# Three-product float32r split of the attention output projection for batches 0 to 5

A Trainium2 kernel in raw Bass, reviewed for correctness before it was run.

## The reference

~~~python
import numpy as np
import jax
import jax.numpy as jnp
def _softmax(x, axis=-1):
    return jax.nn.softmax(x, axis=axis)
def _gelu(x):
    return jax.nn.gelu(x, approximate=True)
def _silu(x):
    return jax.nn.silu(x)
def _sigmoid(x):
    return jax.nn.sigmoid(x)
def _layernorm(x, axis=-1, eps=1e-05):
    m = jnp.mean(x, axis=axis, keepdims=True)
    v = jnp.var(x, axis=axis, keepdims=True)
    return (x - m) / jnp.sqrt(v + eps)
def _scatter_add(tgt, idx, src, axis=0):
    return tgt.at[idx].add(src)
def _segment_sum(src, seg, n):
    return jax.ops.segment_sum(src, seg, n)
kernel_name = 'mk_xattn_ffn_d1_seqx_r4_c909bc'
def setup_inputs(seed: int=0):
    np.random.seed(seed)
    _w = jnp.asarray
    def _rec_inputs():
        import jax
        import jax.numpy as jnp
        _rk = jax.random.key(seed)
        x = 7.22e-05 + 1 * jax.random.normal(jax.random.fold_in(_rk, 1), (8, 256, 512), jnp.float32)
        _lenS = 256 - jax.random.randint(jax.random.fold_in(_rk, 7), (8,), 0, max(1, 256 // 4) + 1, jnp.int32)
        _lenS2 = 256 - jax.random.randint(jax.random.fold_in(_rk, 8), (8,), 0, max(1, 256 // 4) + 1, jnp.int32)
        _ctx_2048P = jax.random.normal(jax.random.fold_in(_rk, 11), (8, 16, 512), jnp.float32)
        _ctx_2048c = jax.random.dirichlet(jax.random.fold_in(_rk, 511), 0.3 * jnp.ones((16,), jnp.float32), (8, 256))
        _ctx_2048t = jnp.einsum('bsk,bkd->bsd', _ctx_2048c, _ctx_2048P)
        _ctx_2048t = _ctx_2048t * jax.lax.rsqrt(jnp.mean(jnp.square(_ctx_2048t)) + 1e-12) * 0.953939
        ctx_2048 = 4.13588e-05 + 0.999923 * (_ctx_2048t + 0.3 * jax.random.normal(jax.random.fold_in(_rk, 611), (8, 256, 512), jnp.float32))
        return (x, ctx_2048)
    x, ctx_2048 = _rec_inputs()
    def _L0_xattn_setup():
        import jax, jax.numpy as jnp
        import numpy as np
        N_HEADS = 16
        K_CH = 256 // N_HEADS
        SCALE = 1.0 / np.sqrt(K_CH)
        key = jax.random.key(seed)
        ks = jax.random.split(key, 10)
        B, C, T = (4, 256, 512)
        Cout = 256
        xavier = lambda k, o, i: jax.random.uniform(k, (o, i), jnp.float32, -1.0, 1.0) * np.sqrt(6.0 / (o + i))
        return {'x': jax.random.normal(ks[0], (B, C, T), jnp.float32), 'c': jax.random.normal(ks[1], (B, C, T), jnp.float32), 'Wq': xavier(ks[2], C, C), 'bq': jnp.zeros((C,), jnp.float32), 'Wk': xavier(ks[3], C, C), 'bk': jnp.zeros((C,), jnp.float32), 'Wv': xavier(ks[4], C, C), 'bv': jnp.zeros((C,), jnp.float32), 'Wo': xavier(ks[5], Cout, C), 'bo': jnp.zeros((Cout,), jnp.float32)}
    _L0_xattn_all = _L0_xattn_setup()
    _L0_xattn_in = {k: v for k, v in _L0_xattn_all.items() if k in ('Wq', 'bq', 'Wk', 'bk', 'Wv', 'bv', 'Wo', 'bo')}
    del _L0_xattn_all
    def _L0_ffn_setup():
        import jax, jax.numpy as jnp
        import numpy as np
        B, S, D = (4, 512, 512)
        E, F, K = (8, 256, 2)
        SF = 256
        EPS = 1e-06
        def _rmsnorm(x, w, eps=EPS):
            var = jnp.mean(x * x, axis=-1, keepdims=True)
            return x * jax.lax.rsqrt(var + eps) * w
        key = jax.random.key(seed)
        ks = jax.random.split(key, 9)
        g = lambda k, shape, scale: jax.random.normal(k, shape, jnp.float32) * scale
        return {'x': g(ks[0], (B, S, D), 1.0), 'rms_weight': jnp.ones((D,), jnp.float32), 'router_w': g(ks[1], (D, E), 0.02), 'w_gate': g(ks[2], (E, D, F), 0.02), 'w_up': g(ks[3], (E, D, F), 0.02), 'w_down': g(ks[4], (E, F, D), 0.02), 'sw_gate': g(ks[5], (D, SF), 0.02), 'sw_up': g(ks[6], (D, SF), 0.02), 'sw_down': g(ks[7], (SF, D), 0.02)}
    _L0_ffn_all = _L0_ffn_setup()
    _L0_ffn_in = {k: v for k, v in _L0_ffn_all.items() if k in ('rms_weight', 'router_w', 'w_gate', 'w_up', 'w_down', 'sw_gate', 'sw_up', 'sw_down')}
    del _L0_ffn_all
    return {'x': x, 'ctx_2048': ctx_2048, 'L0_xattn_Wq': _L0_xattn_in['Wq'], 'L0_xattn_bq': _L0_xattn_in['bq'], 'L0_xattn_Wk': _L0_xattn_in['Wk'], 'L0_xattn_bk': _L0_xattn_in['bk'], 'L0_xattn_Wv': _L0_xattn_in['Wv'], 'L0_xattn_bv': _L0_xattn_in['bv'], 'L0_xattn_Wo': _L0_xattn_in['Wo'], 'L0_xattn_bo': _L0_xattn_in['bo'], 'L0_ffn_rms_weight': _L0_ffn_in['rms_weight'], 'L0_ffn_router_w': _L0_ffn_in['router_w'], 'L0_ffn_w_gate': _L0_ffn_in['w_gate'], 'L0_ffn_w_up': _L0_ffn_in['w_up'], 'L0_ffn_w_down': _L0_ffn_in['w_down'], 'L0_ffn_sw_gate': _L0_ffn_in['sw_gate'], 'L0_ffn_sw_up': _L0_ffn_in['sw_up'], 'L0_ffn_sw_down': _L0_ffn_in['sw_down']}
def reference(x, ctx_2048, L0_xattn_Wq, L0_xattn_bq, L0_xattn_Wk, L0_xattn_bk, L0_xattn_Wv, L0_xattn_bv, L0_xattn_Wo, L0_xattn_bo, L0_ffn_rms_weight, L0_ffn_router_w, L0_ffn_w_gate, L0_ffn_w_up, L0_ffn_w_down, L0_ffn_sw_gate, L0_ffn_sw_up, L0_ffn_sw_down):
    import jax
    import jax.numpy as jnp
    def _L0_xattn_ref(x, c, Wq, bq, Wk, bk, Wv, bv, Wo, bo):
        import jax, jax.numpy as jnp
        import numpy as np
        N_HEADS = 16
        K_CH = 256 // N_HEADS
        SCALE = 1.0 / np.sqrt(K_CH)
        B, C, T = x.shape
        H, K = (N_HEADS, K_CH)
        q = jnp.einsum('oc,bct->bot', Wq, x) + bq[None, :, None]
        k = jnp.einsum('oc,bct->bot', Wk, c) + bk[None, :, None]
        v = jnp.einsum('oc,bct->bot', Wv, c) + bv[None, :, None]
        q = q.reshape(B, H, K, T)
        k = k.reshape(B, H, K, -1)
        v = v.reshape(B, H, K, -1)
        scores = jnp.einsum('bhkt,bhks->bhts', q, k) * SCALE
        p = jax.nn.softmax(scores, axis=-1)
        out = jnp.einsum('bhts,bhks->bhkt', p, v)
        out = out.reshape(B, H * K, T)
        return jnp.einsum('oc,bct->bot', Wo, out) + bo[None, :, None]
    def _L0_ffn_ref(x, rms_weight, router_w, w_gate, w_up, w_down, sw_gate, sw_up, sw_down):
        import jax, jax.numpy as jnp
        import numpy as np
        B, S, D = (4, 512, 512)
        E, F, K = (8, 256, 2)
        SF = 256
        EPS = 1e-06
        def _rmsnorm(x, w, eps=EPS):
            var = jnp.mean(x * x, axis=-1, keepdims=True)
            return x * jax.lax.rsqrt(var + eps) * w
        b, s, d = x.shape
        e = router_w.shape[1]
        h = _rmsnorm(x, rms_weight)
        ht = h.reshape(-1, d)
        t = ht.shape[0]
        logits = ht @ router_w
        probs = jax.nn.softmax(logits, axis=-1)
        topv, topi = jax.lax.top_k(probs, K)
        topv = topv / jnp.sum(topv, axis=-1, keepdims=True)
        w_dense = jnp.zeros((t, e), ht.dtype).at[jnp.arange(t)[:, None], topi].set(topv)
        g = jnp.einsum('td,edf->tef', ht, w_gate)
        u = jnp.einsum('td,edf->tef', ht, w_up)
        eo = jnp.einsum('tef,efd->ted', jax.nn.silu(g) * u, w_down)
        moe = jnp.einsum('te,ted->td', w_dense, eo)
        sh = jax.nn.silu(ht @ sw_gate) * (ht @ sw_up) @ sw_down
        return (moe + sh).reshape(b, s, d)
    x = x + _L0_xattn_ref(_layernorm(x, axis=-1), ctx_2048, L0_xattn_Wq, L0_xattn_bq, L0_xattn_Wk, L0_xattn_bk, L0_xattn_Wv, L0_xattn_bv, L0_xattn_Wo, L0_xattn_bo)
    x = x + _L0_ffn_ref(_layernorm(x, axis=-1), L0_ffn_rms_weight, L0_ffn_router_w, L0_ffn_w_gate, L0_ffn_w_up, L0_ffn_w_down, L0_ffn_sw_gate, L0_ffn_sw_up, L0_ffn_sw_down)
    return x
_drawn_inputs = setup_inputs
def setup_inputs(seed=0):
    import zlib
    import numpy as np
    out = dict(_drawn_inputs(seed))
    spreads = {'L0_xattn_bq': (0.0, 0.1),
     'L0_xattn_bk': (0.0, 0.8),
     'L0_xattn_bv': (0.0, 0.1),
     'L0_xattn_bo': (0.0, 0.1),
     'L0_ffn_rms_weight': (1.0, 0.6)}
    factors = {}
    for name, (base, spread) in spreads.items():
        noise = np.random.default_rng([zlib.crc32(name.encode()), seed]).standard_normal(out[name].shape)
        drawn = base * np.exp(spread * noise) if base else spread * noise
        out[name] = jnp.asarray(drawn.astype(out[name].dtype))
    for name, factor in factors.items():
        out[name] = (out[name] * factor).astype(out[name].dtype)
    return out
~~~

## The kernel before

This version passed the check below.

Parts that the change does not touch are left out, as marked.

~~~python
from contextlib import ExitStack
import concourse.bass as bass
from concourse import mybir
ALU = mybir.AluOpType
ACT = mybir.ActivationFunctionType
BF16 = mybir.dt.bfloat16
F32 = mybir.dt.float32
F32R = mybir.dt.float32r
I32 = mybir.dt.int32
AX_X = mybir.AxisListType.X
P = 128
B, C, T = 8, 256, 512
KCH = 16
SCALE = float(KCH) ** -0.5
HALVES = 2 * B
HH = 8
CT = C // P
TT = T // P
GH = 4
UNITS = HH * TT
STEPS = UNITS // GH
NEWTON = 3
GROUPS2 = HH // GH
HALF_UNITS = UNITS // GROUPS2
FILL = 384
MAXBUF = 3
STBUF = 3
TILES = 2
PAIRS = HH // TILES
HALFP = P // TILES
PARTS = 2
PRODUCTS = 3
SROWS = KCH * PRODUCTS
FIRST = 3
NBUF = 4
LN_EPS, RMS_EPS = 1e-5, 1e-6
E, F, D = 8, 256, T
FT, DT = F // P, D // P
NTILE = B * C // P
TOPK = 2
BLOCKS = NTILE * TOPK + E - 1
GT = 4
GROUPS = NTILE // GT
STORED = 8
YCUT = 2
DY = D // YCUT
def xattn_ffn_kernel(nc, x, ctxt, wqkv_t, wo_t, bias_cols, rms_w, router_t, gate_up, down,
# ... lines 48 to 50 left out
    parts_dram = nc.dram_tensor("parts_dram", [NBUF, 2, PARTS, P, T], F32, kind="Internal").ap()
    den_dram = nc.dram_tensor("den_dram", [HH, T], F32, kind="Internal").ap()
    rec_dram = nc.dram_tensor("rec_dram", [HH, T], F32, kind="Internal").ap()
    num_dram = nc.dram_tensor("num_dram", [HH // GH, GH, KCH, T], F32, kind="Internal").ap()
    h_rows = nc.dram_tensor("h_rows", [NTILE * P + P, D], F32, kind="Internal").ap()
    out_t = [out[0:NTILE * P, :].rearrange("(n p) t -> n p t", p=P) for out in outs]
    rows_dram = nc.dram_tensor("rows_dram", [NBUF, PARTS, HH * TT, P], F32, kind="Internal").ap()
    with ExitStack() as outer:
        def sem(name):
            return outer.enter_context(nc.semaphore(name))
        def sb(name, shape, dt=F32, stack=outer):
            return stack.enter_context(nc.sbuf_tensor(name, shape, dt))
        x_sb = sb("x_sb", [P, B * CT, T])
        ident = sb("ident", [P, P])
        zeros = sb("zeros", [P, D])
        stats = sb("stats", [P, B * CT, 6])
        mv = sb("mv", [P, B * CT, 2])
        rstd = sb("rstd", [P, B * CT])
        rs_a = sb("rs_a", [P, B * CT])
        rs_b = sb("rs_b", [P, B * CT])
        rs_c = sb("rs_c", [P, B * CT])
        rstd2 = sb("rstd2", [P, B * CT])
        with ExitStack() as same_place:
            pv_raw = sb("pv_raw", [P, 2, HH // GH, T], F32, same_place)
        act_parts = sb("act_parts", [P, 2 * HH // GH * T], F32R)
        attn = sb("attn", [P, 2, CT, T])
        recip = sb("recip", [P, T])
        den = sb("den", [P, HH * T // P])
        bo_all = sb("bo_all", [P, CT])
        bias = sb("bias", [P, 4, CT])
        bqk, bo_col, bv_col = bias[:, 0:2, :], bias[:, 2, :], bias[:, 3, :]
        w_o = sb("w_o", [P, CT, C])
        warm = sb("warm", [P, 1])
        with ExitStack() as same_place:
            sh_gu = sb("sh_gu", [P, DT, 2 * F], F32, same_place)
        c_high = sb("c_high", [P, 2, CT, T], F32R)
        with ExitStack() as same_place:
            sh_dn = sb("sh_dn", [P, FT, D], F32, same_place)
        xn_high = sb("xn_high", [P, CT, T], F32R)
        w_rt = sb("w_rt", [P, DT, E])
        rms_bc = sb("rms_bc", [P, D])
        front_loaded = sem("front_loaded")
        shared_loaded = sem("shared_loaded")
        with ExitStack() as same_place:
            rows_or_down = sb("rows_or_down", [P, NTILE * D], F32, same_place)
        stacks = sb("stacks", [P, NTILE * D], F32R)
        with ExitStack() as same_place:
            early = sb("early", [P, NTILE * D], F32, same_place)
        down_high = sb("down_high", [P, NTILE * D], F32R)
        front_ps = outer.enter_context(nc.psum_tensor("front_ps", [P, 3, T], F32))
        tr_ps = front_ps[:, 0:2, :]
# ... lines 102 to 106 left out
        h_stored = sem("h_stored")
        h_turned = sem("h_turned")
        ht_ready = sem("ht_ready")
        lg_ready = sem("lg_ready")
        attn_ctx = ExitStack()
        def asb(name, shape, dt=F32):
            return sb(name, shape, dt, attn_ctx)
        def aps(name, shape, dt=F32):
            return attn_ctx.enter_context(nc.psum_tensor(name, shape, dt))
        STACK = PAIRS * T
        taken = {"early": 0}
        def piece(size):
            low = taken["early"]
            taken["early"] = low + size
            return early[:, low:low + size]
        def stack(name, i):
            if i < 2:
                low = STACK * (i + 2 * (name == "k_stack"))
                return stacks[:, low:low + STACK].rearrange("p (h t) -> p h t", t=T)
            return asb(f"{name}{i}", [P, PAIRS, T], F32R)
        q_stack = [stack("q_stack", i) for i in range(NBUF)]
        k_stack = [stack("k_stack", i) for i in range(NBUF)]
        c_sb = piece(2 * CT * T).rearrange("p (i o t) -> p i o t", i=2, t=T)
        xn = piece(CT * T).rearrange("p (o t) -> p o t", t=T)
        c_low = down_high[:, 0:2 * CT * T].rearrange("p (i o t) -> p i o t", i=2, t=T)
        xn_low = down_high[:, 2 * CT * T:3 * CT * T].rearrange("p (o t) -> p o t", t=T)
        qk32 = piece(2 * T).rearrange("p (i t) -> p i t", t=T)
        parts = piece(2 * PARTS * T).bitcast(F32R).rearrange("p (i s t) -> p i s t", i=2, t=T)
        v_t = [piece(TT * HH * 32).rearrange("p (s h k) -> p s h k", s=TT, k=32) for i in range(2)]
        v_t += [asb(f"v_t{i}", [P, TT, HH, 32]) for i in range(2, NBUF)]
        probs = asb("probs", [P, 2, 4, T])
        negmax = asb("negmax", [P, 2, HH * TT])
        nm_parts = asb("nm_parts", [HH * TT, PARTS, P], F32R)
        with ExitStack() as same_place:
            w_t = sb("w_t", [P, 3, CT, C], F32, same_place)
        w_low = asb("w_low", [P, 3, CT, C], F32R)
        w_high = asb("w_high", [P, 3, CT, C], F32R)
        smax_ps = front_ps
        st_ps = aps("st_ps", [P, STBUF, T])
        pv_ps = aps("pv_ps", [P, T])
        proj_ps = aps("proj_ps", [P, T])
        ident_ready = sem("ident_ready")
        v_ones = sem("v_ones")
        w_loaded = sem("w_loaded")
        wv_loaded = sem("wv_loaded")
        wo_loaded = sem("wo_loaded")
        b_loaded = sem("b_loaded")
        c_loaded = [sem(f"c_loaded{i}") for i in range(2)]
        x_loaded = [sem(f"x_loaded{b}") for b in range(B)]
        bo_ready = sem("bo_ready")
        var_ready = sem("var_ready")
        warmed = sem("warmed")
        dve_step = sem("dve_step")
        xn_ready = sem("xn_ready")
        scale_ready = sem("scale_ready")
        w_high_ready = sem("w_high_ready")
        w_split = sem("w_split")
        c_high_ready = sem("c_high_ready")
        c_split = sem("c_split")
        xn_high_ready = sem("xn_high_ready")
        xn_split = sem("xn_split")
        qk_ready = sem("qk_ready")
        qk32_ready = sem("qk32_ready")
        high_ready = sem("high_ready")
        low_ready = sem("low_ready")
        parts_written = [sem(f"parts_written{i}") for i in range(2)]
        stack_loaded = [sem(f"stack_loaded{i}") for i in range(NBUF)]
        v_ready = sem("v_ready")
        vt_copied = sem("vt_copied")
        s_ready = sem("s_ready")
        max_done = sem("max_done")
        nm_turned = sem("nm_turned")
        nm_high = sem("nm_high")
        ones_set = sem("ones_set")
        ones_loaded = sem("ones_loaded")
        nm_parts_ready = sem("nm_parts_ready")
        rows_written = sem("rows_written")
        first_loaded = sem("first_loaded")
        rows_loaded = [sem(f"rows_loaded{i}") for i in range(NBUF)]
        st_ready = sem("st_ready")
        exp_done = sem("exp_done")
        pv_done = sem("pv_done")
# ... lines 189 to 197 left out
        num_loaded = sem("num_loaded")
        attn_ready = sem("attn_ready")
        y_ready = sem("y_ready")
        stats_ready = sem("stats_ready")
        x1_ready = sem("x1_ready")
        KQ_UNITS = (2, 6)
        FIRST_UNITS = (2, 4, 8, 10)
        AHEAD = 4
        def turn_unit(s):
            return 16 if s == 0 else 12
        def late_units(s):
            return (10, 14) if s == 0 else (18, 26)
# ... lines 210 to 227 left out
        ATTN_START = 1
        LAST = CT * (B - 1)
        EARLY = LAST - CT
        count = {"step": 0, "var": 0}
        def out_batch(s):
            return (s - 3) // 2 if s % 2 == 1 and s >= 3 else None
        def smax_bank(i):
            return smax_ps[:, i % MAXBUF, :]
# ... lines 236 to 245 left out
            sp.dma_start(den[:, :], den_dram.rearrange("h (q r) -> (h q) r", r=HH * T // P)
                         ).then_inc(den_loaded, 16)
        def num_in(sp, n):
            sp.wait_ge(num_written, 16 * GH * (n + 1))
            if n >= 4:
                sp.wait_ge(x1_ready, X1_START + CT * (n // 2 - 1))
            sp.dma_start(attn[:, n // 2 % 2, n % 2, :],
                         num_dram.rearrange("g j k t -> (g j k) t")).then_inc(num_loaded, 16)
        def rec_out(sp, n):
            sp.wait_ge(den_inverted, n + 1)
            sp.wait_ge(attn_ready, ATTN_START + n)
            sp.dma_start(rec_dram.rearrange("h (q r) -> (h q) r", r=HH * T // P), den[:, :]
                         ).then_inc(rec_written, 16)
        def rec_in(sp, n):
            sp.wait_ge(rec_written, 16 * (n + 1))
            sp.dma_start(recip[:, :], rec_dram.rearrange("h (o t) -> h o t", o=1).broadcast_to([HH, KCH, T])
                         ).then_inc(rec_loaded, 16)
        def project_out(pe, b, o, kt, bank):
            if kt == 0 and o == 0:
                pe.wait_ge(attn_ready, ATTN_START + 2 * (b + 1))
                pe.wait_ge(vt_copied, values_before(2 * b + 3))
                pe.wait_ge(nm_parts_ready, turns(min(2 * b + 4, HALVES - 1)))
            if kt == 0 and (b > 0 or o > 0):
                pe.wait_ge(x1_ready, X1_START + 2 * b + o)
            mm = nc.tensor.matmul(bank, w_o[:, kt, o * P:(o + 1) * P], attn[:, b % 2, kt, :],
                                  start=(kt == 0), stop=(kt == CT - 1))
            if kt == CT - 1:
                mm.then_inc(y_ready, 1)
        def chained(dve, ins):
            count["step"] += 1
            ins.then_inc(dve_step, 1)
            dve.wait_ge(dve_step, count["step"])
        def row_stats(dve, lo, hi):
            for b in range(lo // CT, hi // CT):
                dve.wait_ge(x_loaded[b], 16)
                for t in range(CT * b, CT * (b + 1)):
                    last = nc.vector.bn_stats(stats[:, t, :], x_sb[:, t, :])
            chained(dve, last)
        def row_variance(dve, lo, hi):
            for t in range(lo, hi):
                last = nc.vector.bn_aggr(mv[:, t, :], stats[:, t, :])
            chained(dve, last)
            nc.vector.tensor_scalar(rs_a[:, lo:hi], mv[:, lo:hi, 1], LN_EPS, None, ALU.add).then_inc(var_ready, 1)
        def row_rstd(dve, lo, hi, dst, done=None):
            count["var"] += 1
            dve.wait_ge(var_ready, count["var"])
            chained(dve, nc.vector.tensor_scalar(rs_b[:, lo:hi].bitcast(I32), rs_a[:, lo:hi].bitcast(I32), 1, None,
                                                 ALU.arith_shift_right))
            chained(dve, nc.vector.tensor_scalar(rs_b[:, lo:hi].bitcast(I32), rs_b[:, lo:hi].bitcast(I32), -1.0, float(0x5F3759DF),
                                                 ALU.mult, ALU.add))
            for i in range(NEWTON):
                chained(dve, nc.vector.tensor_tensor(rs_c[:, lo:hi], rs_b[:, lo:hi], rs_b[:, lo:hi], ALU.mult))
                chained(dve, nc.vector.scalar_tensor_tensor(out=rs_c[:, lo:hi], in0=rs_c[:, lo:hi], scalar=-0.5, in1=rs_a[:, lo:hi],
                                                            op0=ALU.mult, op1=ALU.mult))
                last = nc.vector.scalar_tensor_tensor(out=(rs_b if i < NEWTON - 1 else dst)[:, lo:hi], in0=rs_c[:, lo:hi], scalar=1.5,
                                                      in1=rs_b[:, lo:hi], op0=ALU.add, op1=ALU.mult)
                if i < NEWTON - 1 or done is None:
                    chained(dve, last)
                else:
                    last.then_inc(done, 1)
        def row_scale(dve, lo, hi, steps=(0, 1, 2)):
            if 0 in steps:
                row_variance(dve, lo, hi)
            if 1 in steps:
                row_rstd(dve, lo, hi, rstd)
                chained(dve, nc.vector.tensor_tensor(rs_a[:, lo:hi], mv[:, lo:hi, 1], rstd[:, lo:hi], ALU.mult))
                chained(dve, nc.vector.tensor_tensor(rs_a[:, lo:hi], rs_a[:, lo:hi], rstd[:, lo:hi], ALU.mult))
                nc.vector.tensor_scalar(rs_a[:, lo:hi], rs_a[:, lo:hi], RMS_EPS, None, ALU.add).then_inc(var_ready, 1)
            if 2 in steps:
                row_rstd(dve, lo, hi, rstd2)
# ... lines 316 to 319 left out
        def divide(eng, n):
            eng.wait_ge(rec_loaded, 16 * (n + 1))
            eng.wait_ge(num_loaded, 16 * (n + 1))
            half = attn[:, n // 2 % 2, n % 2, :]
            eng.tensor_tensor(half, half, recip[:, :], ALU.mult).then_inc(attn_ready, 1)
        def residual(dve, b, o, bank):
            dve.wait_ge(y_ready, 2 * b + o + 1)
            t = CT * b + o
            nc.vector.scalar_tensor_tensor(out=x_sb[:, t, :], in0=bank, scalar=bo_all[:, o:o + 1],
# ... lines 329 to 332 left out
        def make_h(dve, t):
            nc.vector.scalar_tensor_tensor(out=h_all[:, t, :], in0=x_sb[:, t, :], scalar=mv[:, t, 0:1], in1=rms_bc[:, :],
                                           op0=ALU.subtract, op1=ALU.mult).then_inc(h_part, 1)
            dve.wait_ge(h_part, t + 1)
            nc.vector.tensor_scalar(h_all[:, t, :], h_all[:, t, :], rstd[:, t:t + 1], None, ALU.mult).then_inc(h_ready, 1)
        def ht_of(t):
            return ht_all[:, t // GT, :, t % GT * P:(t % GT + 1) * P]
        def turned_h(t):
            return tr_ps[:, t % 2, :].rearrange("p (a t) -> p a t", a=DT)
        def turn_h(pe, t):
# ... lines 343 to 349 left out
            for a in range(DT):
                mm = nc.tensor.transpose(tr_ps[:, t % 2, a * P:(a + 1) * P], h_all[:, t, a * P:(a + 1) * P], ident[:, :])
            mm.then_inc(h_turned, 1)
        def logits(pe, t):
            pe.wait_ge(ht_ready, t + 1)
            for a in range(DT):
                mm = nc.tensor.matmul(lg_ps[:, t, :], ht_all[:, t // GT, a, t % GT * P:(t % GT + 1) * P], w_rt[:, a, :],
                                      start=(a == 0), stop=(a == DT - 1))
            mm.then_inc(lg_ready, 1)
        def store_h(pool, t):
            pool.wait_ge(h_ready, t + 1)
            nc.gpsimd.dma_start(h_rows[t * P:(t + 1) * P, :], h_all[:, t, :]).then_inc(h_stored, 16)
        def rows_half_out(eng, g):
            eng.wait_ge(nm_parts_ready, g + 1)
# ... lines 364 to 372 left out
        with nc.Block() as block:
            @block.sync
            def _(sp):
# ... lines 376 to 378 left out
                sp.dma_start(w_t[:, 2, :, :], wqkv_t[:, 2, :, :]).then_inc(wv_loaded, 16)
                sp.dma_start(w_o[:, :, :], wo_t).then_inc(wo_loaded, 16)
                def load_x(lo, hi):
                    for b in range(lo, hi):
# ... lines 383 to 428 left out
                for s in range(HALVES):
# ... lines 430 to 448 left out
                    if s == HALVES - 3:
# ... lines 450 to 452 left out
                        sp.dma_start(sh_dn[:, :, :], sh_down).then_inc(shared_loaded, 16)
            @block.gpsimd
            def _(pool):
                for b in range(2):
                    nc.gpsimd.dma_start(c_sb[:, b, :, :], c_t[b]).then_inc(c_loaded[b], 16)
                nc.gpsimd.memset(ident[:, :], 0.0).then_inc(ident_ready, 1)
                pool.wait_ge(ident_ready, 1)
                nc.gpsimd.affine_select(out=ident[:, :], in_=ident[:, :], compare_op=ALU.not_equal, fill=1.0,
                                        base=0, pattern=[[-1, P]], channel_multiplier=1).then_inc(ident_ready, 1)
                pool.wait_ge(ident_ready, 2)
                nc.gpsimd.memset(probs[0:PARTS, 0, :, :], 1.0).then_inc(ones_set, 1)
                for i in range(2):
                    nc.gpsimd.memset(v_t[i][:, :, :, KCH:32], 1.0).then_inc(v_ones, 1)
                def high(n, i):
                    pool.wait_ge(qk32_ready, 2 * n + i + 1)
                    pool.wait_ge(parts_written[i], 16 * n)
                    nc.gpsimd.tensor_copy(parts[:, i, 0, :], qk32[:, i, :]).then_inc(high_ready, 1)
                def low(n, i):
                    pool.wait_ge(high_ready, 2 * n + i + 1)
                    nc.gpsimd.tensor_tensor(parts[:, i, 1, :], qk32[:, i, :], parts[:, i, 0, :].bitcast(F32),
                                            ALU.subtract).then_inc(low_ready, 1)
                def normalize(b):
                    pool.wait_ge(qk_ready, 4 * b)
                    pool.wait_ge(xn_ready, 2)
                    if b >= 4:
                        pool.wait_ge(scale_ready, 1)
                    for ct in range(CT):
                        t = CT * b + ct
                        last = nc.gpsimd.tensor_scalar(xn[:, ct, :], x_sb[:, t, :], mv[:, t, 0:1], rstd[:, t:t + 1],
                                                       ALU.subtract, ALU.mult)
                    last.then_inc(xn_ready, 1)
                def split_xn(b):
                    pool.wait_ge(xn_ready, b + 1)
                    nc.gpsimd.tensor_copy(xn_high[:, :, :], xn).then_inc(xn_high_ready, 1)
                    pool.wait_ge(xn_high_ready, b - 1)
                    nc.gpsimd.tensor_tensor(xn_low, xn, xn_high[:, :, :].bitcast(F32), ALU.subtract).then_inc(xn_split, 1)
                def split_c(b):
                    pool.wait_ge(c_loaded[b % 2], 16 * (b // 2 + 1))
                    nc.gpsimd.tensor_copy(c_high[:, b % 2, :, :], c_sb[:, b % 2, :, :]).then_inc(c_high_ready, 1)
                    pool.wait_ge(c_high_ready, b - 1)
                    nc.gpsimd.tensor_tensor(c_low[:, b % 2, :, :], c_sb[:, b % 2, :, :], c_high[:, b % 2, :, :].bitcast(F32),
                                            ALU.subtract).then_inc(c_split, 1)
                def split_w(i, lo, hi):
                    nc.gpsimd.tensor_copy(w_high[:, lo:hi, :, :], w_t[:, lo:hi, :, :]).then_inc(w_high_ready, 1)
                    pool.wait_ge(w_high_ready, i + 1)
                    nc.gpsimd.tensor_tensor(w_low[:, lo:hi, :, :], w_t[:, lo:hi, :, :], w_high[:, lo:hi, :, :].bitcast(F32),
                                            ALU.subtract).then_inc(w_split, 1)
                for n in range(FIRST):
                    for i in range(2):
                        if n == FIRST - 1:
                            high(n, i)
                        low(n, i)
                for i in range(2, NBUF):
                    nc.gpsimd.memset(v_t[i][:, :, :, KCH:32], 1.0).then_inc(v_ones, 1)
                for s in range(HALVES):
                    if s + 3 < HALVES:
                        for i in range(2):
                            high(s + 3, i)
                            low(s + 3, i)
                    b = (s + 4) // 2
                    if s % 2 == 0 and b < B:
                        pool.wait_ge(v_ready, 2 * (b - 1))
                        nc.gpsimd.dma_start(c_sb[:, b % 2, :, :], c_t[b]).then_inc(c_loaded[b % 2], 16)
                        normalize(b)
                        split_xn(b)
                        split_c(b)
                    if s == 0:
                        pool.wait_ge(qk_ready, 2 * (FIRST + 1))
                        split_w(0, 0, 2)
                        pool.wait_ge(v_ready, 2 * 2)
                        split_w(1, 2, 3)
                    if s == HALVES - 1:
                        for t in range(STORED):
                            store_h(pool, t)
                    if s > 0:
                        divide(pool, s - 1)
                    if s == 1:
                        pool.wait_ge(zeros_ready, 1)
                        nc.gpsimd.dma_start(h_rows[NTILE * P:, :], zeros[:, :]).then_inc(dump_cleared, 16)
                        for i in range(YCUT):
                            nc.gpsimd.dma_start(outs[i][NTILE * P:, :], zeros[:, 0:DY]).then_inc(dump_cleared, 16)
                pool.wait_ge(dump_cleared, 16 * (1 + YCUT))
            @block.scalar
            def _(act):
                def qk_bias(n, i):
                    act.wait_ge(qk_ready, 2 * n + i + 1)
                    if n > 0:
                        act.wait_ge(low_ready, 2 * n + i - 1)
                    nc.scalar.activation(qk32[:, i, :], proj_ps[:, :], ACT.Identity,
                                         bias=bqk[:, i, n % 2:n % 2 + 1]).then_inc(qk32_ready, 1)
                def v_copy(b, r):
                    act.wait_ge(v_ready, 2 * b + r + 1)
                    if b >= 2:
                        act.wait_ge(pv_done, STEPS * (2 * b - 2))
                    pieces = proj_ps[:, :].rearrange("p (s c h k) -> p s c h k", s=2, c=2, k=KCH)
                    for half in range(2):
                        last = nc.scalar.activation(v_t[(2 * b + half) % NBUF][:, 2 * r:2 * r + 2, :, 0:KCH],
                                                    pieces[:, :, half, :, :], ACT.Copy)
                    last.then_inc(vt_copied, 1)
                act.wait_ge(b_loaded, 16)
                nc.scalar.activation(warm[:, :], bias[:, 0, 0:1], ACT.Exp, scale=0.0).then_inc(warmed, 1)
                act.wait_ge(warmed, 1)
                for n in range(2):
                    qk_bias(n, 0)
                    qk_bias(n, 1)
                v_copy(0, 0)
                v_copy(0, 1)
                act.wait_ge(ones_set, 1)
                for i in range(NBUF):
                    for tile in range(TILES):
                        low = HALFP * tile + SROWS
                        act.dma_start(k_stack[i][low:low + PARTS, :, :].bitcast(F32), probs[0:PARTS, 0, :, :]
                                      ).then_inc(ones_loaded, 16)
# ... lines 566 to 595 left out
            def _(pe):
# ... lines 597 to 599 left out
                pe.wait_ge(w_loaded, 16)
                def filler(bank):
                    nc.tensor.matmul(bank, zeros[:, 0:P], zeros[:, 0:bank.shape[-1]], start=True, stop=True)
                def project_qk(n, i, kts=range(CT)):
# ... lines 604 to 635 left out
                    if CT - 1 in kts:
                        mm.then_inc(qk_ready, 1)
                def project_v(b, r):
                    if r == 1:
# ... lines 640 to 644 left out
                    for i in range(2):
# ... lines 646 to 649 left out
                        for kt in range(CT):
# ... lines 651 to 653 left out
                            else:
                                for j, (src, w) in enumerate(((c_high, w_high), (c_high, w_low), (c_low, w_high))):
                                    mm = nc.tensor.matmul(there, src[:, b % 2, kt, here], w[:, 2, kt, :],
                                                          start=(kt == 0 and j == 0), stop=(kt == CT - 1 and j == PRODUCTS - 1))
                    mm.then_inc(v_ready, 1)
                def max_pass(n, u):
                    buf = n % NBUF
# ... lines 661 to 670 left out
                def turn_first(g):
                    if g == 0:
                        pe.wait_ge(qk32_ready, 2 * FIRST)
                    else:
                        pe.wait_ge(nm_parts_ready, 1)
# ... lines 676 to 678 left out
                def turn_max(n):
# ... lines 680 to 682 left out
                    pe.wait_ge(max_done, UNITS * (n + 1))
                    nc.tensor.transpose(proj_ps[0:UNITS, 0:P], negmax[:, n % 2, :], ident[:, :]).then_inc(nm_turned, 1)
                def scores(s, u):
                    g, st, j = u // (GH * TT), u // GH % TT, u % GH
# ... lines 687 to 700 left out
                def pv(k):
# ... lines 702 to 708 left out
                    for j in range(GH):
                        mm = nc.tensor.matmul(pv_ps[32 * j:32 * j + 32, :], v_t[n % NBUF][:, st, GH * g + j, :],
                                              probs[:, k % 2, j, :], start=(st == 0), stop=(st == TT - 1),
                                              tile_position=(0, 32 * j))
                    mm.then_inc(pv_done, 1)
                for n in range(2):
                    for i in range(2):
                        project_qk(n, i)
                pe.wait_ge(wv_loaded, 16)
                for r in range(2):
                    project_v(0, r)
                pe.wait_ge(wo_loaded, 16)
                pe.wait_ge(b_loaded, 16)
                for o in range(CT):
                    for kt in range(CT):
                        mm = nc.tensor.matmul(st_ps[:, 0, o:o + 1], w_o[:, kt, o * P:(o + 1) * P], bv_col[:, kt:kt + 1],
                                              start=(kt == 0), stop=(kt == CT - 1))
                mm.then_inc(bo_ready, 1)
                for _ in range(3):
                    filler(pv_ps[:, :])
# ... lines 729 to 783 left out
            def _(dve):
# ... lines 785 to 805 left out
                def max_parts(i, units):
# ... lines 807 to 811 left out
                    nc.vector.tensor_tensor(nm_parts[0:units, 1, :], proj_ps[0:units, 0:P], nm_parts[0:units, 0, :].bitcast(F32),
                                            ALU.subtract).then_inc(nm_parts_ready, 1)
                nc.vector.memset(zeros[:, :], 0.0).then_inc(zeros_ready, 1)
                nc.vector.memset(recip[:, :], 0.0).then_inc(attn_ready, ATTN_START)
                row_stats(dve, 0, CT)
                row_variance(dve, 0, CT)
# ... lines 818 to 887 left out
        def tps(name, shape, dt=F32):
            return token_ctx.enter_context(nc.psum_tensor(name, shape, dt))
# ... lines 890 to 897 left out
        RING = 4
# ... lines 899 to 901 left out
        NR = 8
# ... lines 903 to 907 left out
        SLOTS = TOPK * NTILE
        VALS = 5
# ... lines 910 to 922 left out
        KEPT = 2
# ... lines 924 to 970 left out
        OUT_AFTER = GT - 1
        with nc.Block() as block:
            @block.sync
            def _(sp):
# ... lines 975 to 985 left out
                def store_base(t):
                    sp.wait_ge(shared_added, t + 1)
                    for i in range(YCUT):
                        sp.dma_start(out_t[i][t], x_sb[:, t, DY * i:DY * (i + 1)]
                                     ).then_inc(base_first if t < 2 * RING else base_rest, 16)
                for t in range(2 * RING):
                    store_base(t)
# ... lines 993 to 1000 left out
            def _(pool):
                nc.gpsimd.iota(iota_i[:, :], [[1, P]], base=0, channel_multiplier=0).then_inc(const_ready, 1)
                nc.gpsimd.memset(ones_bf[:, :], 1.0).then_inc(const_ready, 1)
                nc.gpsimd.iota(ids_i[:, :], [[P, NTILE + 1]], base=0, channel_multiplier=1).then_inc(ids_ready, 1)
                pool.wait_ge(const_ready, 2)
                nc.gpsimd.affine_select(out=before[:, :], in_=ones_bf[:, :], compare_op=ALU.is_ge, fill=0.0,
# ... lines 1007 to 1022 left out
                for k in range(BLOCKS):
                    pool.wait_ge(y_copied, k + 1)
                    for i in range(YCUT):
                        if k >= 1:
                            pool.wait_ge(y_added[i], 16 * k)
                        nc.gpsimd.indirect_dma_start(
                            outs[i], bass.IndirectOffsetOnAxis(ap=row_i[:, k:k + 1], axis=0),
                            y_sb[:, k % RING, DY * i:DY * (i + 1)], None, compute_op=ALU.add).then_inc(y_added[i], 16)
                    if k + RING < BLOCKS:
                        gather(k + RING)
# ... lines 1033 to 1087 left out
            def _(pe):
                def shared_gates(j, which=(0, 1)):
# ... lines 1090 to 1098 left out
                    if 1 in which:
                        mm.then_inc(shgu_ready, 1)
                def shared_down(t):
                    g = t // GT
# ... lines 1103 to 1107 left out
                    for c in range(FT):
                        mm = nc.tensor.matmul(tr_ps[:, t % 2, :], sh_act[:, g % 2, c, t % GT * P:(t % GT + 1) * P],
                                              sh_dn[:, c, :], start=(c == 0), stop=(c == FT - 1))
                    mm.then_inc(shdn_ready, 1)
                def out_last(o):
                    pe.wait_ge(ht_ready, EARLY + 1 + o)
# ... lines 1114 to 1147 left out
                for i in range(SLOTS):
                    mm = nc.tensor.matmul(found_ps[:, :], in_part[:, i, :],
                                          in_block[:, i, :, :].rearrange("p v k -> p (v k)"),
                                          start=(i == 0), stop=(i == SLOTS - 1))
                mm.then_inc(found_ready, 1)
                shared_gates(7)
                for t in range(2 * GT, 3 * GT):
# ... lines 1155 to 1157 left out
                def turn_in(k):
# ... lines 1159 to 1163 left out
                    for a in range(DT):
                        mm = nc.tensor.transpose(tr_ps[:, k % 2, a * P:(a + 1) * P], h_in[:, k % RING, a * P:(a + 1) * P],
                                                 ident[:, :])
                    mm.then_inc(in_turned, 1)
                def down(k, expert):
                    pe.wait_ge(actT_ready, k + 1)
# ... lines 1170 to 1173 left out
                    for a in range(FT):
                        for i, (act, w) in enumerate(((act_high, w_dn_high), (act_high, w_dn_low), (act_low, w_dn_high))):
                            mm = nc.tensor.matmul(y_ps[:, k % 2, :], act[:, a, :], w[:, bass.ds(expert, 1), a, :],
                                                  start=(a == 0 and i == 0), stop=(a == FT - 1 and i == PRODUCTS - 1))
                    mm.then_inc(dn_ready, 1)
                def turn_act(k):
                    pe.wait_ge(act_ready, k + 1)
                    if k >= 1:
                        pe.wait_ge(actT_ready, k)
                    for a in range(FT):
                        mm = nc.tensor.transpose(at_ps[:, a, :], act_gu[:, a * P:(a + 1) * P], ident[:, :])
                    mm.then_inc(act_turned, 1)
                expert_reg = [pe.alloc_register(f"expert_reg{i}") for i in range(2)]
                def load_expert(k):
# ... lines 1188 to 1195 left out
                for k in range(BLOCKS):
# ... lines 1197 to 1200 left out
                    for a in range(DT):
                        mm = nc.tensor.matmul(gu_ps[:, :], h_t[:, k % 2, a, :], w_gu[:, bass.ds(expert, 1), a, :],
                                              start=(a == 0), stop=(a == DT - 1))
                    mm.then_inc(gu_ready, 1)
                    if k + 1 < BLOCKS:
                        turn_in(k + 1)
# ... lines 1207 to 1213 left out
            def _(dve):
                V = nc.vector
# ... lines 1216 to 1268 left out
                V.tensor_tensor(chosen[:, :, :], M1, M2, ALU.add).then_inc(chosen_ready, 1)
                V.tensor_tensor(small[:, 2, :], small[:, 1, :], small[:, 0, :], ALU.subtract).then_inc(gap_ready, 1)
                dve.wait_ge(cnt_ready, 1)
                chained(dve, V.tensor_copy(TOT, cnt_ps[:, 1, :, :]))
# ... lines 1273 to 1352 left out
                V.tensor_tensor(weight[:, :], found[:, 2, :], found[:, 4, :], ALU.add)
                V.tensor_scalar(row_i[:, :], found[:, 0, :], dump[:, 0:1], None, ALU.add).then_inc(row_ready, 1)
                shared_act(7)
                def split_down(e):
                    dve.wait_ge(wdn_high, e + 1)
                    V.tensor_tensor(w_dn_low[:, e, :, :], w_dn[:, e, :, :], w_dn_high[:, e, :, :].bitcast(F32),
                                    ALU.subtract).then_inc(wdn_low, 1)
                for e in range(E):
                    shared_add(NTILE - E + e)
                    split_down(e)
                def turn_copy(k):
# ... lines 1364 to 1367 left out
                    dve.wait_ge(actH_ready, k + 1)
                    V.tensor_tensor(act_low, at_ps[:, :, :], act_high.bitcast(F32), ALU.subtract).then_inc(actT_ready, 1)
                for k in range(BLOCKS):
                    if k >= 1:
# ... lines 1372 to 1378 left out
def kernel(**inputs):
# ... lines 1380 to 1409 left out
    for name, value in laid.items():
        a = np.ascontiguousarray(value)
        arrays[f"in_{name}"] = a
        args.append(nc.dram_tensor(f"in_{name}", a.shape, mybir.dt.from_np(a.dtype), kind="ExternalInput").ap())
    for i in range(YCUT):
        args.append(nc.dram_tensor(f"out_{i}", (B * C + P, DY), F32, kind="ExternalOutput").ap())
# ... lines 1416 to 1419 left out
~~~

## The change

The output projection of the attention layer ran as a plain fp32 matmul. For the first six batches the change splits `w_o` and the normalised attention output into a float32r high part and a float32r remainder. It then sums high·high, high·low and low·high in the same PSUM group, as the q, k and v projections already do. To save space, `attn_low` takes the place of `attn`, and `attn_high` takes the place of `qk32` between two of its uses. The last two batches keep the fp32 matmul.

~~~diff
--- before.py
+++ after.py
@@ -72,9 +72,11 @@
         rstd2 = sb("rstd2", [P, B * CT])
         with ExitStack() as same_place:
             pv_raw = sb("pv_raw", [P, 2, HH // GH, T], F32, same_place)
         act_parts = sb("act_parts", [P, 2 * HH // GH * T], F32R)
-        attn = sb("attn", [P, 2, CT, T])
+        with ExitStack() as same_place:
+            attn = sb("attn", [P, 2, CT, T], F32, same_place)
+        attn_low = sb("attn_low", [P, 2, CT, T], F32R)
         recip = sb("recip", [P, T])
         den = sb("den", [P, HH * T // P])
         bo_all = sb("bo_all", [P, CT])
         bias = sb("bias", [P, 4, CT])
@@ -127,8 +129,11 @@
         q_stack = [stack("q_stack", i) for i in range(NBUF)]
         k_stack = [stack("k_stack", i) for i in range(NBUF)]
         c_sb = piece(2 * CT * T).rearrange("p (i o t) -> p i o t", i=2, t=T)
         xn = piece(CT * T).rearrange("p (o t) -> p o t", t=T)
+        attn_high = down_high[:, 3 * CT * T:3 * CT * T + 2 * T].rearrange("p (i t) -> p i t", t=T)
+        w_o_high = asb("w_o_high", [P, CT, C], F32R)
+        w_o_low = asb("w_o_low", [P, CT, C], F32R)
         c_low = down_high[:, 0:2 * CT * T].rearrange("p (i o t) -> p i o t", i=2, t=T)
         xn_low = down_high[:, 2 * CT * T:3 * CT * T].rearrange("p (o t) -> p o t", t=T)
         qk32 = piece(2 * T).rearrange("p (i t) -> p i t", t=T)
         parts = piece(2 * PARTS * T).bitcast(F32R).rearrange("p (i s t) -> p i s t", i=2, t=T)
@@ -160,8 +165,12 @@
         xn_ready = sem("xn_ready")
         scale_ready = sem("scale_ready")
         w_high_ready = sem("w_high_ready")
         w_split = sem("w_split")
+        wo_high_ready = sem("wo_high_ready")
+        wo_split = sem("wo_split")
+        attn_high_ready = sem("attn_high_ready")
+        attn_split = sem("attn_split")
         c_high_ready = sem("c_high_ready")
         c_split = sem("c_split")
         xn_high_ready = sem("xn_high_ready")
         xn_split = sem("xn_split")
@@ -266,10 +275,20 @@
                 pe.wait_ge(vt_copied, values_before(2 * b + 3))
                 pe.wait_ge(nm_parts_ready, turns(min(2 * b + 4, HALVES - 1)))
             if kt == 0 and (b > 0 or o > 0):
                 pe.wait_ge(x1_ready, X1_START + 2 * b + o)
-            mm = nc.tensor.matmul(bank, w_o[:, kt, o * P:(o + 1) * P], attn[:, b % 2, kt, :],
-                                  start=(kt == 0), stop=(kt == CT - 1))
+            cols = slice(o * P, (o + 1) * P)
+            if b < B - 2:
+                if kt == 0 and o == 0:
+                    pe.wait_ge(wo_split, 1)
+                    pe.wait_ge(attn_split, b + 1)
+                for j, (w, a) in enumerate(((w_o_high, attn_high[:, kt, :]), (w_o_high, attn_low[:, b % 2, kt, :]),
+                                            (w_o_low, attn_high[:, kt, :]))):
+                    mm = nc.tensor.matmul(bank, w[:, kt, cols], a, start=(kt == 0 and j == 0),
+                                          stop=(kt == CT - 1 and j == PRODUCTS - 1))
+            else:
+                mm = nc.tensor.matmul(bank, w_o[:, kt, cols], attn[:, b % 2, kt, :],
+                                      start=(kt == 0), stop=(kt == CT - 1))
             if kt == CT - 1:
                 mm.then_inc(y_ready, 1)
         def chained(dve, ins):
             count["step"] += 1
@@ -485,8 +504,14 @@
                     pool.wait_ge(xn_ready, b + 1)
                     nc.gpsimd.tensor_copy(xn_high[:, :, :], xn).then_inc(xn_high_ready, 1)
                     pool.wait_ge(xn_high_ready, b - 1)
                     nc.gpsimd.tensor_tensor(xn_low, xn, xn_high[:, :, :].bitcast(F32), ALU.subtract).then_inc(xn_split, 1)
+                def split_attn(b):
+                    pool.wait_ge(attn_ready, ATTN_START + 2 * (b + 1))
+                    nc.gpsimd.tensor_copy(attn_high[:, :, :], attn[:, b % 2, :, :]).then_inc(attn_high_ready, 1)
+                    pool.wait_ge(attn_high_ready, b + 1)
+                    nc.gpsimd.tensor_tensor(attn_low[:, b % 2, :, :], attn[:, b % 2, :, :], attn_high[:, :, :].bitcast(F32),
+                                            ALU.subtract).then_inc(attn_split, 1)
                 def split_c(b):
                     pool.wait_ge(c_loaded[b % 2], 16 * (b // 2 + 1))
                     nc.gpsimd.tensor_copy(c_high[:, b % 2, :, :], c_sb[:, b % 2, :, :]).then_inc(c_high_ready, 1)
                     pool.wait_ge(c_high_ready, b - 1)
@@ -520,8 +545,16 @@
                         pool.wait_ge(qk_ready, 2 * (FIRST + 1))
                         split_w(0, 0, 2)
                         pool.wait_ge(v_ready, 2 * 2)
                         split_w(1, 2, 3)
+                    if s == 1:
+                        pool.wait_ge(wo_loaded, 16)
+                        nc.gpsimd.tensor_copy(w_o_high[:, :, :], w_o[:, :, :]).then_inc(wo_high_ready, 1)
+                        pool.wait_ge(wo_high_ready, 1)
+                        nc.gpsimd.tensor_tensor(w_o_low[:, :, :], w_o[:, :, :], w_o_high[:, :, :].bitcast(F32),
+                                                ALU.subtract).then_inc(wo_split, 1)
+                    if out_batch(s) is not None and out_batch(s) < B - 2:
+                        split_attn(out_batch(s))
                     if s == HALVES - 1:
                         for t in range(STORED):
                             store_h(pool, t)
                     if s > 0:
@@ -537,8 +570,10 @@
                 def qk_bias(n, i):
                     act.wait_ge(qk_ready, 2 * n + i + 1)
                     if n > 0:
                         act.wait_ge(low_ready, 2 * n + i - 1)
+                    if i == 0 and n >= FIRST + 1 and out_batch(n - 4) is not None:
+                        act.wait_ge(y_ready, CT * (out_batch(n - 4) + 1))
                     nc.scalar.activation(qk32[:, i, :], proj_ps[:, :], ACT.Identity,
                                          bias=bqk[:, i, n % 2:n % 2 + 1]).then_inc(qk32_ready, 1)
                 def v_copy(b, r):
                     act.wait_ge(v_ready, 2 * b + r + 1)
~~~

## The check

The check is the build for the chip, then a run in the instruction-level simulator with its race detector on. The run must end, and the outputs must be finite and agree with the reference within bounds. The ways it can end:

A. it passes
B. a data race: two accesses to the same memory (SBUF, PSUM or DRAM) that nothing orders, a PSUM bank conflict among them
C. a semaphore race: a wait that different increments can meet, or an increment or clear that is not ordered with a wait and can change what the wait sees
D. deadlock or hang: instructions wait on each other for ever, whether the build finds the cycle, the simulator stops, or the run times out
E. NaN or inf turns up in an output or on the way
F. wrong values: finite, but they differ from the reference by more than the check allows
G. a read of memory that was never written or still holds another tile's data, or an access out of bounds
H. the build refuses the kernel: no space, an operand or instruction that the hardware rules do not allow, or a check of the builder such as low-precision accumulation
I. the chip stops the program with an error

## The review, before the run

**Aliases.** `early` is filled in order:
- `c_sb` 0–2047
- `xn` 2048–3071
- `qk32` 3072–4095
- `parts` 4096–6143
- `v_t` 6144–8191

`down_high` lies on `early`, so `attn_high` at 3072–4095 is exactly `qk32`. `attn_low` reuses the just-freed `attn`, the idiom of `sh_gu`/`c_high`.

**`attn_high` against `qk32`.** At odd step s, with b = (s-3)/2, Pool finishes `high(s+3)` and `low(s+3)` and then runs `split_attn(b)`.
- The next ACT write to `qk32` is n = s+4. The new wait is `y_ready >= CT*(out_batch(n-4)+1)`, which is 2(b+1): both output halves have read `attn_high`. It guards n = 7, 9, 11, 13 and 15. The i = 1 write and even n follow in ACT order.
- `split_attn(b+1)` must follow the reads of `project_out(b)`. The chain is `y_ready`, then `qk_bias(s+4)`, `qk32_ready`, and Pool's `high(s+4)` at step s+1. For the last split (b = 5, s = 13) it runs through n = 15. Safe.
- Pool's own reads of `qk32` in `low(s+3, 1)` come just before the `tensor_copy` that overwrites it, with no wait on `low_ready`. This is a write after a read on one engine and the same partitions, so each Q7 core sees program order. The Trainium skill's GPSIMD page asks for a semaphore when one core reads what another wrote, which is not the case here. This place deserves the least trust, since a strict detector could object.

**`attn` and `attn_low`.**
- The wait for `ATTN_START + 2*(b+1)` equals s. By then Pool has issued divides 0 to s-2, so attn_ready reaches 1+(s-1) = s. It is met and covers both halves of batch b.
- The in-place subtraction waits for `attn_high_ready >= b+1`.
- The buffer's next writer, `num_in`, waits for `x1_ready` of batch b, hence after PE's reads.
- The following `divide(s-1)` touches the other buffer.

**`w_o` parts.** Pool waits for `wo_loaded`, then `wo_high_ready`. PE waits for `wo_split`, first needed at step 3 and raised at Pool step 1.

**Deadlock.** `project_out(b)` waits for `attn_split`, which needs only `low(s+3)` (projection units 2 and 6) and earlier divides. Its waits on `vt_copied` and `nm_parts_ready` point to `proj_ps`, at the late units. `project_qk(s+4)` belongs to step s+1, so ACT's new `y_ready` wait is already implied by `qk_ready`. No cycle found.

**PSUM group.** `start` is only at kt = 0, j = 0; `stop` only at kt = 1, j = 2. `y_ready` still rises once per half. The bank reuse wait on `x1_ready` is unchanged.

**After the last split.** Tiles of the token phase may lie over this part of `early` near the end. PE reads `attn_high` for b = 5 at step 13. A turned tile is copied after PE transposes in `tr_ps`, which the max passes hold until later. If `h_all` lies there instead, the constant `EARLY` = 12 suggests its statistics follow the residual of batch 5, but those lines are not shown. Batches 6 and 7 avoid the area.

**Space.** The visible SBUF sum before is about 207,776 bytes per partition. The two new weight tensors add 4,096, giving about 211,900. The skill's SBUF page leaves 224-16 KiB, about 208 KiB, so it fits by about 1 KiB if the omitted lines allocate no more than that.

**Types and numerics.** Every new float32r matmul operand is written through a float32r tensor, like `c_high` and `c_low`. Shapes are 128×128 by 512. The dropped low·low term is at or below fp32-level significance, and the router inputs already rest on projections split this way. Four more semaphores are harmless.

A 0.78, B 0.10, C 0.01, D 0.03, E 0.01, F 0.03, G 0.01, H 0.03, I 0.00

Forecast: A

## The result

The version failed with a data race.

~~~text
RaceCondition: Single-core race (core 0)
WRITE(down_high) without proper synchronization with prior op READ(early) which is Pool instruction #63, but this WRITE is only synchronized with Pool instructions through #62.
Prior Instruction I-757 :  PL TensorTensor wait:S[high_ready]>=14 out=[dt.float32r@early_set+5632:[[8192, 128], [1, 512]]] in=[dt.float32@early_set+3584:[[8192, 128], [1, 512]], dt.float32@early_set+5120:[[8192, 128], [1, 512]]] op=AluOpType.subtract  update:S[low_ready]++1
Current Instruction I-759 :  PL TensorCopy wait:S[attn_ready]>=3 out=[dt.float32r@down_high_set+3072:[[8192, 128], [1, 1024]]] in=[dt.float32@attn_set:[[2048, 128], [1, 1024]]]  update:S[attn_high_ready]++1
~~~

## The repair

A later version passed the same check. Against the failing version:

~~~diff
--- before.py
+++ after.py
@@ -501,18 +501,19 @@
                                                        ALU.subtract, ALU.mult)
                     last.then_inc(xn_ready, 1)
                 def split_xn(b):
                     pool.wait_ge(xn_ready, b + 1)
                     nc.gpsimd.tensor_copy(xn_high[:, :, :], xn).then_inc(xn_high_ready, 1)
                     pool.wait_ge(xn_high_ready, b - 1)
                     nc.gpsimd.tensor_tensor(xn_low, xn, xn_high[:, :, :].bitcast(F32), ALU.subtract).then_inc(xn_split, 1)
                 def split_attn(b):
                     pool.wait_ge(attn_ready, ATTN_START + 2 * (b + 1))
+                    pool.wait_ge(low_ready, 2 * min(2 * b + 7, HALVES))
                     nc.gpsimd.tensor_copy(attn_high[:, :, :], attn[:, b % 2, :, :]).then_inc(attn_high_ready, 1)
                     pool.wait_ge(attn_high_ready, b + 1)
                     nc.gpsimd.tensor_tensor(attn_low[:, b % 2, :, :], attn[:, b % 2, :, :], attn_high[:, :, :].bitcast(F32),
                                             ALU.subtract).then_inc(attn_split, 1)
                 def split_c(b):
                     pool.wait_ge(c_loaded[b % 2], 16 * (b // 2 + 1))
                     nc.gpsimd.tensor_copy(c_high[:, b % 2, :, :], c_sb[:, b % 2, :, :]).then_inc(c_high_ready, 1)
                     pool.wait_ge(c_high_ready, b - 1)
                     nc.gpsimd.tensor_tensor(c_low[:, b % 2, :, :], c_sb[:, b % 2, :, :], c_high[:, b % 2, :, :].bitcast(F32),
~~~

## Why

**The place.** `attn_high` is `down_high[:, 3 * CT * T:3 * CT * T + 2 * T]`, columns 3072 to 4095. `down_high` lies over `early`, where `c_sb` takes 0–2047, `xn` 2048–3071 and `qk32` 3072–4095. So `attn_high` and `qk32` are the same bytes.

**The two instructions.** The earlier one waits for `high_ready` at 14. In `low(n, i)` that wait is `2 * n + i + 1`, so n = 6 and i = 1. It reads `early` at 3584, which is `qk32[:, 1, :]`, and at 5120, which is `parts[:, 1, 0, :]`. It writes 5632, `parts[:, 1, 1, :]`. Pool calls `low(s + 3, i)`, so this is loop trip s = 3.

The later one waits for `attn_ready` at 3, which is `ATTN_START + 2 * (b + 1)` with b = 0. It writes `down_high` at 3072, 1024 elements wide. That is the `tensor_copy` in `split_attn(0)`. `out_batch(3)` is 0, so it belongs to the same trip. Its second half overwrites 3584–4095, which `low(6, 1)` reads.

**What orders them.** Both are Pool instructions, in program order. The checker wants completion known through a semaphore. `low(6, 1)` itself waits for `high_ready` at 14, which `high(6, 1)` raises just before it. That fits the message's "through #62" against #63.

The wait on `attn_ready` adds nothing newer. The value 3 is the memset's 1 plus `divide(0)` and `divide(1)`. Pool issues those at trips 1 and 2, before the `low` of trip 3. `low(6, 1)` signals only `low_ready`, and `split_attn` does not wait for it.

**Other trips.** The same arithmetic holds for b = 1 to 4. `attn_ready` at s covers divides up to s-2, issued at trip s-1, while the last `low` is issued at trip s. For b = 5, s is 13 and `s + 3 < HALVES` is false. The last `low` is then `low(15, 1)` at trip 12, ahead of `divide(11)`, which the wait for 13 needs. If the checker counts completion as a prefix of the Pool queue, as "through" suggests, that trip was already ordered. The run stopped at b = 0, so none of this was shown.

**The repair.** It is one line: `pool.wait_ge(low_ready, 2 * min(2 * b + 7, HALVES))`. `low(n, i)` gives increment number 2n+i+1, so `low(2b+6, 1)` brings `low_ready` to 2(2b+7). For b = 0 that is 14, exactly the named instruction. For b = 5 the `min` gives 32, the total; without it the wait would ask for 34 and never be met.

The wait cannot deadlock on Pool's own order, because those `low` instructions stand earlier in the same queue. It gives the missing completion edge and cures the race as the checker defines it. The diff holds no other change, and the later version passed. The aliases, the new `y_ready` wait in `qk_bias` and the three-product sum were therefore accepted as they stood.

**Not settled.** The evidence does not show whether the unrepaired order ever changes a value. No outputs of the failing version are shown.

## On a chip

Probably only the checker objects. The Trainium skill's GPSIMD Engine Reference says that each Q7 core serves its own 16 partitions and starts the next instruction once its share of the last is finished. It measures stale reads only across cores, and here both instructions cover the same 128 partitions. The page does not measure a write after a read within one core, so harm on a chip is neither shown nor excluded.

## The review in hindsight

The review found the exact pair and gave data races as a whole 10 percent. It wrote that the reads in `low(s+3, 1)` come "just before the `tensor_copy` that overwrites it, with no wait on `low_ready`", and called it the place that deserves the least trust.

The step the forecast leaned on is "This is a write after a read on one engine and the same partitions, so each Q7 core sees program order." That argues about the chip, while the check was the simulator's race detector. The review added that "a strict detector could object", but its forecast still rested on the detector accepting program order.

The code hinted the other way. Pool waits on a semaphore it raises itself before it reads its own result: `pool.wait_ge(high_ready, 2 * n + i + 1)` stands at the head of `low`. The overwrite of `parts` in `high` waits for `parts_written`, and `normalize` waits for `qk_ready` before it rewrites `xn`; those two semaphores are raised by other queues' work, so they are weaker evidence.

The review had also counted that `attn_ready` covers divides "0 to s-2". Set beside the `low` of step s, that count shows that the `attn_ready` wait in `split_attn` does not reach it.

## What to carry to other kernels

When a change gives a buffer a second tenant, list the last reader of the old tenant and find the semaphore wait or explicit drain that covers that instruction. This holds even when reader and new writer share an engine, because here the race detector did not take the order of the Pool queue as completion. Compare the wait with the newest instruction it proves finished: a wait that an earlier trip's work satisfies says nothing about work issued since. If the count is a formula over trips, check the last trip too, where work may stop being issued; here the `min` with `HALVES` keeps the repair from waiting for increments that never come.
